# A change to a kernel

A Trainium2 kernel in raw Bass. Each change is traced through the code before it is run; then its result is given, and at the end why.

## The inputs

From the reference program:

~~~python
kernel_name = 'mk_perceiver_d1_seqx_r8_0be8db'
~~~

The reference program's inputs, by name, type and shape:

~~~text
x: float32 [1, 64, 512]
ctx_4096: float32 [1, 6272, 512]
L0_xattn_Wq: float32 [512, 4096]
L0_xattn_bq: float32 [4096]
L0_xattn_Wkv: float32 [512, 2048]
L0_xattn_bkv: float32 [2048]
L0_xattn_Wo: float32 [4096, 512]
L0_xattn_bo: float32 [512]
L0_attn_codes_attn: int32 [4, 512, 512]
L0_attn_scales_attn: float32 [4, 512, 8]
L0_attn_codes_gu: int32 [2, 1792, 512]
L0_attn_scales_gu: float32 [2, 1792, 8]
L0_attn_codes_down: int32 [512, 1792]
L0_attn_scales_down: float32 [512, 28]
L0_attn_lora_A_h: float32 [6, 16, 512]
L0_attn_lora_A_down: float32 [16, 1792]
L0_attn_lora_B_attn: float32 [4, 512, 16]
L0_attn_lora_B_gu: float32 [2, 1792, 16]
L0_attn_lora_B_down: float32 [512, 16]
L0_ffn_W_base: float32 [512, 512]
L0_ffn_b_base: float32 [512]
L0_ffn_enc0: float32 [32, 512]
L0_ffn_enc1: float32 [8, 512]
L0_ffn_coefs0: float32 [3, 512, 32]
L0_ffn_coefs1: float32 [3, 512, 8]
L0_ffn_mask0: bool [3, 512, 32]
L0_ffn_mask1: bool [3, 512, 8]
~~~

## The kernel

This version passes the check below. Parts that the changes do not touch are left out, as marked.

~~~python
from contextlib import ExitStack
import numpy as np
import concourse.bass as bass
from concourse import mybir
ALU = mybir.AluOpType
ACT = mybir.ActivationFunctionType
AX_X = mybir.AxisListType.X
F32 = mybir.dt.float32
F32R = mybir.dt.float32r
I32 = mybir.dt.int32
U16 = mybir.dt.uint16
U8 = mybir.dt.uint8
BF16 = mybir.dt.bfloat16
P = 128
HID = 512
KT = HID // P
TOK = 64
KEYS = 6272
D = 128
NKV = 8
G = 4
NH = NKV * G
ROWS = G * TOK
RT = ROWS // P
CT = 7
CHUNK = CT * P
NCH = KEYS // CHUNK
HALF = CHUNK // 2
SCALE = float(1.0 / np.sqrt(D))
FFN = 1792
FT = FFN // P
RANK = 16
R0, R1, NEXP = 32, 8, 3
RR = R0 + R1
QBLK = 64
NF4 = [-1.0, -0.6961928009986877, -0.5250730514526367, -0.39491748809814453, -0.28444138169288635,
       -0.18477343022823334, -0.09105003625154495, 0.0, 0.07958029955625534, 0.16093020141124725,
       0.24611230194568634, 0.33791524171829224, 0.44070982933044434, 0.5626170039176941,
       0.7229568362236023, 1.0]
TW = 512
def lines_above():
    return [(NF4[p + 1] - NF4[p], NF4[p] - (NF4[p + 1] - NF4[p]) * p) for p in (8, 10, 12, 14)]
def lines_below():
    slopes = [NF4[p] - NF4[p + 1] for p in (0, 2, 4)] + [(NF4[5] - NF4[7]) / 2.0]
    return [(a, -NF4[p] - a * p) for a, p in zip(slopes, (0, 2, 4, 6))]
LINES = lines_above() + lines_below()
ATT_TILES = 4 * KT
GU_COLS = 2 * FFN // TW
GU_TILES = KT * GU_COLS
NT = ATT_TILES + GU_TILES + FT
EXTRA = NT - NCH * NKV
PIECE = CHUNK // 4
PIECES = KT * (CHUNK // PIECE)
PT_TILES = 4
PLACES = 5
FIRST_WQ_PIECE = 5
def ctx_piece(s, pair, place):
    if s > 0:
        piece = PLACES * pair + place
    elif pair == 0:
        piece = (0, 1, PIECES, 2, 3)[place]
    else:
        piece = PLACES * pair + place - 1
    return piece if piece < PIECES and s < NCH - 1 else None
EPS = 1e-5
HIGHEST = 3.0e38
def split_matmuls(nc, out, hi, lo, rhi, rlo, start=True, stop=True):
    nc.tensor.matmul(out, hi, rhi, start=start, stop=False)
    nc.tensor.matmul(out, hi, rlo, start=False, stop=False)
    return nc.tensor.matmul(out, lo, rhi, start=False, stop=stop)
def wait_apart(eng, sem, value, passed):
    eng.wait_ge(sem, value)
    eng.sem_inc(passed, 1)
def perceiver_block(nc, x, ctx_t, wq, bq, wkv, bk, bv, wo, bo, codes, scales, lora_a, lora_a_down, lora_b,
                    lora_b_down, w_base, b_base, enc, coefs, mask, fourier, ident_in, out):
    with ExitStack() as top:
        def sem(name):
            return top.enter_context(nc.semaphore(name))
        where = {}
        def sb(stack, name, shape, dt):
            handle = stack.enter_context(nc.sbuf_tensor(name, shape, dt))
            where[name] = nc.sbuf_base - 4 * int(np.prod(shape[1:]))
            return handle
        def psum(stack, name, shape):
            return stack.enter_context(nc.psum_tensor(name, shape, F32))
        weights = nc.dram_tensor("expanded_weights", [NT - EXTRA, P, TW], F32).ap()
        ident = sb(top, "ident", [P, P], F32)
        acc = sb(top, "acc", [P, NKV, RT, D], F32)
        denom = sb(top, "denom", [P, NKV, RT], F32)
        mins = sb(top, "mins", [P, NKV, RT, 4], F32)
        bv_sb = sb(top, "bv_sb", [P, NKV], F32)
        phase1 = ExitStack()
        wkv_hi = sb(phase1, "wkv_hi", [P, KT, 2 * NKV * D], F32R)
        wkv_lo = sb(phase1, "wkv_lo", [P, KT, 2 * NKV * D], F32R)
        q_hi = sb(phase1, "q_hi", [P, NKV, ROWS], F32R)
        q_lo = sb(phase1, "q_lo", [P, NKV, ROWS], F32R)
        bk_sb = sb(phase1, "bk_sb", [P, NKV], F32)
        even_hi = sb(phase1, "ctx_even_hi", [P, KT, CHUNK], F32R)
        even_lo = sb(phase1, "ctx_even_lo", [P, KT, CHUNK], F32R)
        whole(nc, ctx_t, x, wq, bq, wkv, bk, bv, codes, scales, weights, wo, bo, lora_a, lora_a_down, lora_b, lora_b_down,
              w_base, b_base, enc, coefs, mask, fourier, ident_in, out, ident, acc, denom, mins, bk_sb, bv_sb, wkv_hi,
              wkv_lo, q_hi, q_lo, even_hi, even_lo, where, sem, sb, psum)
        phase1.close()
def whole(nc, ctx_t, x, wq, bq, wkv, bk, bv, codes, scales, weights, wo, bo, lora_a, lora_a_down, lora_b, lora_b_down,
          w_base, b_base, enc, coefs, mask, fourier, ident_in, out, ident, acc, denom, mins, bk_sb, bv_sb, wkv_hi,
          wkv_lo, q_hi, q_lo, even_hi, even_lo, where, sem, sb, psum):
    with ExitStack() as st:
        ctx_st = sb(st, "ctx_st", [P, PIECE], F32)
        ctx_hi = [even_hi, sb(st, "ctx_odd_hi", [P, KT, CHUNK], F32R)]
        ctx_lo = [even_lo, sb(st, "ctx_odd_lo", [P, KT, CHUNK], F32R)]
        v_hi = sb(st, "v_hi", [P, CT, 2 * D], F32R)
# ... lines 112 to 138 left out
        pt_psum, pt_rounded, pt_split = sem("pt_psum"), sem("pt_rounded"), sem("pt_split")
        o_psum, o_out, ot_psum, ot_added = sem("o_psum"), sem("o_out"), sem("ot_psum"), sem("ot_added")
        code_in, scale_in = sem("code_in"), sem("scale_in")
        code_narrow, offsets_ready = sem("code_narrow"), sem("offsets_ready")
# ... lines 143 to 146 left out
        NB = NCH * NKV
        ACT_LINES = ((2, 2), (5, 5), (1, 1), (4, 4))
        SPLIT_TILE = 4
        def value_tiles(i):
            if i in (0, NB - 2):
                return range(CT)
            if i in (1, NB - 1):
                return range(0)
            return range(SPLIT_TILE) if i % 2 == 0 else range(SPLIT_TILE, CT)
# ... lines 156 to 166 left out
        def v_use(s, h, t):
            return kv_number["v", (NKV * s + h) // 2, t]
        def k_use(s, h, c):
            return kv_number["k", NKV * s + h, c]
        LAST_KV = v_use(NCH - 1, NKV - 2, CT - 1)
        def v_bank(i, t):
            if i == NB - 2 and t >= SPLIT_TILE:
                return 1 - t % 2
            return t % 2
        LATE_QUERY = 6
        def query_place(h):
            return p_o[:, 0:TW // 2] if h < LATE_QUERY else p_ot[:, 0:TW // 2]
        def k_place(h, c):
            return p_s[:, 0, 0:HALF] if c == 0 else p_kv[:, h % 2, 0:HALF]
        def s_place(h, c, r):
            return p_s[:, r, 0:HALF] if c == 0 else p_kv[:, r if h % 2 == 0 else 1 - r, 0:HALF]
        RING_ODD = 6
        WB = RING_ODD + 4 * (NKV // 2)
        WO_SLOTS = NH // 2
        SLOTS = (NH + NT - EXTRA) // 2 + KT // 2
        ITEMS = SLOTS + KT // 2
        GU_FIRST = ATT_TILES
        GU_PAIRS = GU_COLS // 2
        GU_STEPS = GU_PAIRS + 1
        LAST = GU_COLS - 1
        UPPER = slice(TOK, 2 * TOK)
        LOWER = slice(0, TOK)
        FOUR = range(WO_SLOTS + 3 * KT // 2, WO_SLOTS + 3 * KT // 2 + KT // 2)
        AHEAD = ((0, 3), (3, 6), (6, 9), (9, 12), (12, 14), (14, 16), (16, 18), (18, 22))
        SUMMED = range(WO_SLOTS, WO_SLOTS + 3 * KT // 2)
        LAST_I = NB - 1
        def over(name, shape, place, skip=0):
            return nc.alloc_sbuf_tensor_at(name, shape, F32, offset=where[place] + skip)
        wkv_raw = over("wkv_raw", [P, KT, 2 * NKV * D], "wkv_lo")
        ctx_raw = over("ctx_raw", [P, KT, CHUNK], "ctx_even_lo")
# ... lines 202 to 217 left out
        ring_lo = over("ring_lo", [P, KT, 2 * NKV * D], "wkv_lo")
        def place_in_turn(place, tensors):
            got, skip = [], 0
            for name, shape in tensors:
                got.append(over(name, shape, place, skip))
                skip += -(-4 * int(np.prod(shape[1:])) // 32) * 32
            return got
# ... lines 225 to 245 left out
        WO_BANK, TURN_BANK, RANK_BANK, QKV_BANK, DOWN_BANK = 2, 3, 4, 5, 7
        GU_BANKS = (5, 6, 2)
# ... lines 248 to 263 left out
        HALF_COLS = [slice(i * TW // 2, (i + 1) * TW // 2) for i in range(2)]
        HALVES = (LOWER, UPPER)
# ... lines 266 to 275 left out
        def tile_quarters(n):
            m = n % WB
            if m < RING_ODD:
                return ring_odd[:, m].rearrange("p t (b c) -> p (t b) c", b=2)
            pair, which = divmod(m - RING_ODD, 4)
            slab = ring_hi if which % 2 == 0 else ring_lo
            first = (which // 2 * NKV + 2 * pair) * D
            return slab[:, :, first:first + 2 * D]
        def last_use(m):
            if m < RING_ODD:
                return v_use(NCH - 2, NKV - 2, CT - 1)
            pair, which = divmod(m - RING_ODD, 4)
            if which < 2:
                return k_use(NCH - 1, 2 * pair, 1)
            return v_use(NCH - 1, 2 * pair, CT - 1)
        def tile_of(n, j):
            return tile_quarters(n)[:, 2 * j:2 * j + 2]
        def as_quarters(bank):
            return bank.rearrange("p (b c) -> p b c", b=2)
        def tile_number(n, j):
            tile = 2 * n - NH - (KT if n > FOUR[-1] else 0)
            pair, k = divmod((tile - GU_FIRST) // 2, KT)
            if tile >= GU_FIRST and pair < GU_PAIRS:
                return GU_FIRST + 2 * KT * pair + KT * j + k
            return tile + j
        def tile_source(n, j):
# ... lines 302 to 308 left out
        SECOND_KEY = NKV
        def wkv_piece(slab, w):
            if w == 0 or w == SECOND_KEY:
                return slab[:, :, (w // NKV) * D:(w // NKV + 1) * D]
            first = (w % 2 * NKV + w // 2 * 2) * D
            return slab[:, :, first:first + 2 * D]
        def wkv_turn(w):
            return 2 if w == SECOND_KEY else w if w < 2 else w + 1
        FIRST_PARTS = ((0, 0, 1), (0, 1, 1), (1, 0, 2), (2, 0, 1), (2, 1, 1), (3, 0, 1), (3, 1, 1))
        FIRST_DONE = ((1, 2), (3, 3), (4, 5), (6, 7))
        def place_of(k):
            return 2 * (k % 2) + k // 2
        TURNS = ("z", "a", "y", "z2")
        def step(name):
            if name not in names:
                names[name] = sem(name)
            return names[name]
        block = st.enter_context(nc.Block())
        @block.sync
        def _(sp):
            def load_ctx(s, piece, first=False):
                if not first:
                    sp.wait_ge(ctx_split, PIECES * (s - 1) + piece)
                k, q = piece // 4, piece % 4
                sp.dma_start(ctx_st[:], ctx_t[s, k, :, q * PIECE:(q + 1) * PIECE]).then_inc(ctx_in, 16)
            def codes_of(n, first=False):
                if not first:
                    sp.wait_ge(code_narrow, n)
                sp.dma_start(code[:], codes[n]).then_inc(code_in, 16)
            def scales_of(n, first=False):
                if not first:
                    sp.wait_ge(scaled, n)
                for b in range(2):
                    sp.dma_start(scale[b * QBLK:(b + 1) * QBLK, :],
                                 scales[n, b].partition_broadcast(QBLK)).then_inc(scale_in, 16)
# ... lines 344 to 354 left out
            def tile_out(n):
                sp.wait_ge(scaled, n + 1)
                sp.dma_start(weights[n], slots[:, 3, :]).then_inc(weight_out, 16)
            def move_probs(i):
                if i > 0:
                    sp.wait_ge(pt_psum, 4 * i)
                for r in range(RT):
                    sp.wait_ge(exp_ready, 2 * i + 1 + r)
                    sp.dma_start(probs_r[:, r].bitcast(F32), probs[:, r]).then_inc(probs_moved, 16)
            def ring_slots(h):
                first, end = AHEAD[h]
                sp.wait_ge(kv_psum, max(last_use(m) for m in range(first, end)) + 1)
                for n in range(first, end):
                    load_slot(n)
            def load_wq(h):
                if h >= 2:
                    sp.wait_ge(q_psum, h - 1)
                sp.dma_start(wq_sb[h % 2][:], wq[:, :, h * TW:(h + 1) * TW]).then_inc(wq_in[h % 2], 16)
            def load_wkv(w):
                sp.dma_start(wkv_piece(wkv_raw, w), wkv_piece(wkv, w)).then_inc(wkv_in[w], 16)
# ... lines 375 to 387 left out
            def chunk(s, last):
                for pair in range(NKV // 2):
                    n = NKV * s + 2 * pair
                    start = n == 0
                    def load(place):
                        piece = ctx_piece(s, pair, place)
                        if piece is not None:
                            load_ctx(s + 1, piece, start and piece == 0)
                    end = last and pair == NKV // 2 - 1
                    if start:
                        load_wq(3)
# ... lines 399 to 427 left out
                    if last:
                        ring_slots(2 * pair)
                    if last and pair == 0:
                        for dst, src in ((co, coefs), (mk, mask)):
                            sp.dma_start(dst[:], src).then_inc(coef_in, 16)
# ... lines 433 to 436 left out
                    if end:
                        ring_slots(2 * pair + 1)
                        for dst, src in rows:
                            sp.dma_start(dst, src).then_inc(rows_in, 16)
# ... lines 441 to 451 left out
                    if last and not end:
                        ring_slots(2 * pair + 1)
            chunk(0, False)
            for s in range(1, NCH - 1):
# ... lines 456 to 469 left out
        def _(pool):
            def split_ctx(s, piece, half):
                n, k = PIECES * (s - 1) + piece, piece // 4
                keys = slice(piece % 4 * PIECE, (piece % 4 + 1) * PIECE)
                wait_apart(pool, ctx_rounded, n + 1, pool_passed)
                nc.gpsimd.tensor_tensor(ctx_lo[half][:, k, keys], ctx_st[:], ctx_hi[half][:, k, keys].bitcast(F32),
                                        ALU.subtract).then_inc(ctx_split, 1)
            def narrow(n, first=False):
                wait_apart(pool, code_in, 16 * (n + 1), pool_passed)
                if not first:
                    wait_apart(pool, act_lines, 4 * n, pool_passed)
                    wait_apart(pool, pool_lines, 4 * n, pool_passed)
                nc.gpsimd.tensor_copy(code16[:], code[:]).then_inc(code_narrow, 1)
            def line(j, slot):
                nc.gpsimd.tensor_scalar(slots[:, slot, :], code16[:], LINES[j][0], LINES[j][1], ALU.mult,
                                        ALU.add).then_inc(pool_lines, 1)
# ... lines 486 to 493 left out
            def last_lines(n):
                wait_apart(pool, merged, 6 * n + 2, pool_passed)
                line(7, 1)
                line(6, 3)
            def join(n):
# ... lines 499 to 505 left out
                if n == NB:
                    wait_apart(pool, w_used, WO_SLOTS + len(FOUR), pool_passed)
                place = slots[:, 3, :] if n < NB else extra[:, n - NB, :]
                nc.gpsimd.tensor_tensor(place, slots[:, 0, :], scale[:], ALU.mult).then_inc(scaled, 1)
            def sum_coefs():
                wait_apart(pool, coef_in, 32, pool_passed)
# ... lines 512 to 537 left out
            def chunk(s, par, last):
                for pair in range(NKV // 2):
                    n = NKV * s + 2 * pair
                    def split(place):
                        piece = ctx_piece(s, pair, place)
                        if piece is not None:
                            split_ctx(s + 1, piece, 1 - par)
                    if s == 0 and pair == 2:
                        wait_apart(pool, q_split, NKV, pool_passed)
                        nc.gpsimd.memset(acc[:, NKV // 2:NKV], 0.0).then_inc(cleared, 1)
                    if last and pair == 1:
                        sum_coefs()
                    end = last and pair == NKV // 2 - 1
                    last_lines(n)
                    narrow(n + 1)
                    split(0)
                    add_rowsum(n, 2 * pair)
                    split(1)
                    join(n)
# ... lines 557 to 560 left out
                    split(3)
                    add_rowsum(n + 1, 2 * pair + 1)
                    if end:
                        wait_apart(pool, kv_psum, LAST_KV + 1, pool_passed)
# ... lines 565 to 592 left out
        def _(pe):
            def project_keys(place, half, h, c, k):
                cols = slice(h * D, (h + 1) * D)
                keys = slice(c * HALF, (c + 1) * HALF)
                m = split_matmuls(nc, place, wkv_hi[:, k, cols], wkv_lo[:, k, cols],
                                  ctx_hi[half][:, k, keys], ctx_lo[half][:, k, keys],
                                  start=(k == 0), stop=(k == KT - 1))
                if k == KT - 1:
                    m.then_inc(kv_psum, 1)
            def turn_output(i):
                pe.wait_ge(o_out, i + 1)
                if i == 0:
                    pe.wait_ge(q_biased, NKV)
                else:
                    pe.wait_ge(ot_added, i)
                for r in range(RT):
                    m = nc.tensor.transpose(p_ot[:, r * D:(r + 1) * D], o_t[:, r * P:(r + 1) * P], ident[:])
                m.then_inc(ot_psum, 1)
            def turn_probs(i, c):
                if i < NB - 1:
                    pe.wait_ge(probs_moved, 32 * (i + 1))
                else:
                    pe.wait_ge(exp_ready, 2 * i + 2)
                if 4 * i + c >= 2:
                    pe.wait_ge(pt_split, 4 * i + c - 1)
                for t in range(2 * c, min(2 * c + 2, CT)):
                    for r in range(RT):
                        col = (t % 2) * ROWS + r * P
                        keys = slice(t * P, (t + 1) * P)
                        if i < NB - 1:
                            m = nc.tensor.transpose(p_t[:, c % 2, col:col + P].bitcast(F32R), probs_r[:, r, keys], ident_r[:])
                        else:
                            m = nc.tensor.transpose(p_t[:, c % 2, col:col + P], probs[:, r, keys], ident[:])
                m.then_inc(pt_psum, 1)
            def query_product(h):
                pe.wait_ge(wq_in[h % 2], 16 * (h // 2 + 1))
                if h >= LATE_QUERY:
                    pe.wait_ge(q_biased, h)
                elif h >= 1:
                    pe.wait_ge(q_out, h)
                for k in range(KT):
                    for i in range(2):
                        m = nc.tensor.matmul(query_place(h)[HALVES[i], :], xt[:, k], wq_sb[h % 2][:, k, HALF_COLS[i]],
                                             start=(k == 0), stop=(k == KT - 1))
                m.then_inc(q_psum, 1)
            def query_turn(h):
                pe.wait_ge(q_out, h + 1)
                if h >= 1:
                    pe.wait_ge(q_biased, h)
                for k in range(2):
                    m = nc.tensor.transpose(p_ot[:, ROWS + k * P:ROWS + (k + 1) * P], q_part[:, k * D:(k + 1) * D], ident[:])
                m.then_inc(q_turned, 1)
# ... lines 645 to 655 left out
            def value_tile(i, h, half, t):
                use = kv_number["v", i // 2, t]
                pe.wait_ge(scores_out, 4 * i + 4)
                pe.wait_ge(kv_split, use - 1)
                pair = h // 2 * 2
                cols = slice((NKV + pair) * D, (NKV + pair + 2) * D)
                for k in range(KT):
                    keys = slice(t * P, (t + 1) * P)
                    m = split_matmuls(nc, p_kv[:, v_bank(i, t), 0:2 * D], ctx_hi[half][:, k, keys],
                                      ctx_lo[half][:, k, keys], wkv_hi[:, k, cols], wkv_lo[:, k, cols],
                                      start=(k == 0), stop=(k == KT - 1))
                m.then_inc(kv_psum, 1)
            def weigh_values(i, first, last):
                if first == 0 and i > 0:
                    pe.wait_ge(o_out, i)
                pe.wait_ge(pt_split, 4 * i + (2 if last <= PT_TILES else 4))
                pe.wait_ge(kv_split, kv_number["v", i // 2, last - 1] + 1)
                d = slice((i % 2) * D, (i % 2 + 1) * D)
                for t in range(first, last):
                    m = split_matmuls(nc, p_o[:, 0:ROWS], v_hi[:, t, d], v_lo[:, t, d], pt_hi[:, t % PT_TILES],
                                      pt_lo[:, t % PT_TILES], start=(t == 0), stop=(t == CT - 1))
                if last == CT:
                    m.then_inc(o_psum, 1)
            used = [0]
            def next_slot():
                n = used[0]
                used[0] += 1
                pe.wait_ge(w_in[n % WB], 32 * (n // WB + 1))
                return n
# ... lines 685 to 691 left out
            def stream_apart(bank, lhs, first):
                n = next_slot()
                for j in range(2):
                    m = nc.tensor.matmul(as_quarters(bank[HALVES[j], :]), lhs, tile_of(n, j), start=first, stop=False)
                m.then_inc(w_used, 1)
            def turn(src, dst):
                for k in range(2):
                    m = nc.tensor.transpose(dst[:, k * P:(k + 1) * P], src[:, k * P:(k + 1) * P], ident[:])
                m.then_inc(step("turned"), 1)
            def mean_and_turn(n, src):
                pe.wait_ge(step("rows"), n + 1)
                nc.tensor.matmul(pb[RANK_BANK][:, 2 * P:2 * P + TOK], row_sums[:, n:n + 1].broadcast_to([P, P]),
                                 two_idents[:], start=True, stop=True).then_inc(step("mean_psum"), 1)
                turn(src, pb[TURN_BANK])
            def swap_moments(n):
                pe.wait_ge(step("moments"), n + 1)
                for i in range(2):
                    m = nc.tensor.matmul(pb[TURN_BANK][HALVES[i], 3 * P:3 * P + 6], ident[:, HALVES[1 - i]],
                                         stats[:, n, 0], start=True, stop=True)
                m.then_inc(step("swapped"), 1)
            def into_rank(dst, lhs, rhs, name):
                for k in range(len(lhs)):
                    m = nc.tensor.matmul(dst, lhs[k], rhs[k], start=(k == 0), stop=(k == len(lhs) - 1))
                m.then_inc(step(name), 1)
            wo_psum, qkv_psum, down_psum = pb[WO_BANK], pb[QKV_BANK], pb[DOWN_BANK]
            def turn_attention(h):
                pe.wait_ge(divided, h + 1)
                if h >= 2:
                    pe.wait_ge(attn_t, h - 1)
                for r in range(RT):
                    m = nc.tensor.transpose(pb[h % 2][:, r * P:(r + 1) * P], acc[:, h, r, :], ident[:])
                m.then_inc(attn_turned, 1)
            def add_low_rank(bank, lhs, rhs):
                for i in range(2):
                    m = nc.tensor.matmul(bank[HALVES[i], 0:TW // 2], lhs, rhs[:, HALF_COLS[i]], start=False, stop=True)
                return m
            def project_out(h, half=None):
                pe.wait_ge(attn_t, h + 1)
                for g in range(0, G, 2) if half is None else (2 * half,):
                    stream(wo_psum, [ot[:, h, (g + j) * TOK:(g + j + 1) * TOK] for j in range(2)], h + g == 0,
                           h == NKV - 1 and g == G - 2)
            def next_keys(i, h, half, c):
                nh, nhalf = (h + 1, half) if h + 1 < NKV else (0, 1 - half)
                if c == 0:
                    pe.wait_ge(scores_out, 4 * i + 1)
                else:
                    pe.wait_ge(scores_out, 4 * i + 4)
                    pe.wait_ge(kv_split, kv_number["k", i, 1] - 1)
                for k in range(KT):
                    project_keys(k_place(h, c), nhalf, nh, c, k)
            def first_block(h, half):
                scores(0, h)
                query_product(1)
                pe.wait_ge(wkv_split, wkv_turn(1) + 1)
                for t in value_tiles(0):
                    if t == 0:
                        query_turn(1)
                    if t == 2:
                        query_product(2)
                    if t == 4:
                        query_turn(2)
                    if t == 5:
                        query_product(3)
                    value_tile(0, h, half, t)
                query_turn(3)
                query_product(4)
                pe.wait_ge(wkv_split, wkv_turn(SECOND_KEY) + 1)
                next_keys(0, h, half, 0)
                query_turn(4)
                query_product(5)
                next_keys(0, h, half, 1)
            def block_work(s, h, half):
                i = NKV * s + h
                scores(i, h)
                if i == 1:
                    query_turn(5)
                    pe.wait_ge(ident_r_in, 16)
                if i == 2:
                    query_product(7)
                turn_probs(i - 1, 0)
                turn_probs(i - 1, 1)
                if s == 0 and h + 1 < NKV:
                    pe.wait_ge(wkv_split, wkv_turn((h + 1) // 2 * 2) + 1)
                if h + 1 == NKV:
                    pe.wait_ge(ctx_split, PIECES * (s + 1))
                next_keys(i, h, half, 0)
                if i == 2:
                    query_turn(7)
                weigh_values(i - 1, 0, SPLIT_TILE)
                turn_probs(i - 1, 2)
                turn_probs(i - 1, 3)
                if i > 2:
                    turn_output(i - 2)
                if s == 0 and h % 2 == 0:
                    pe.wait_ge(wkv_split, wkv_turn(h + 1) + 1)
                for t in value_tiles(i)[:SPLIT_TILE]:
                    value_tile(i, h, half, t)
                if i == 2:
                    turn_output(0)
                next_keys(i, h, half, 1)
                if i == 1:
                    query_product(6)
                weigh_values(i - 1, SPLIT_TILE, CT)
                if i == 1:
                    query_turn(6)
                for t in value_tiles(i)[SPLIT_TILE:]:
                    value_tile(i, h, half, t)
            def last_block():
                i = NB - 1
                scores(i, NKV - 1)
                turn_probs(i - 1, 0)
                turn_probs(i - 1, 1)
                turn_output(i - 2)
                pe.wait_ge(scores_out, 4 * NB)
                turn_attention(0)
                turn_attention(1)
                project_out(0)
                weigh_values(i - 1, 0, SPLIT_TILE)
                turn_probs(i - 1, 2)
                turn_probs(i - 1, 3)
                project_out(1)
                weigh_values(i - 1, SPLIT_TILE, CT)
                turn_attention(2)
                turn_probs(i, 0)
                turn_attention(3)
                project_out(2)
                turn_output(i - 1)
                turn_probs(i, 1)
                turn_attention(4)
                project_out(3)
                weigh_values(i, 0, SPLIT_TILE)
                turn_probs(i, 2)
                turn_probs(i, 3)
                project_out(4)
            pe.wait_ge(cleared, 1)
            for _ in range(8):
                nc.tensor.matmul(p_t[:, 0, 0:2 * P], acc[:, 0, 0, :], acc[:, 0, :, :].rearrange("p r d -> p (r d)"),
                                 start=True, stop=True)
            pe.wait_ge(wkv_split, 1)
            for k in range(KT):
                for c in range(2):
                    pe.wait_ge(first_split, FIRST_DONE[k][c])
                    project_keys(k_place(NKV - 1, c), 0, 0, c, k)
                if k == 0:
                    pe.wait_ge(ident_in_sb, 16)
                    pe.wait_ge(xhat_ready, 1)
                    for kx in range(KT):
                        t = nc.tensor.transpose(p_ot[:, kx * TOK:(kx + 1) * TOK], xhat[:, kx * P:(kx + 1) * P],
                                                ident[0:TOK, 0:TOK])
                    t.then_inc(xt_psum, 1)
            pe.wait_ge(xt_ready, 1)
            query_product(0)
            query_turn(0)
            first_block(0, 0)
            for s in range(NCH):
# ... lines 847 to 860 left out
            project_out(5, 0)
            turn_output(NB - 1)
            project_out(5, 1)
            project_out(6)
# ... lines 865 to 963 left out
                if n == 3:
                    turn_gated(GU_PAIRS)
            low_down(0, FT - EXTRA)
            pe.wait_ge(step("h_t"), GU_STEPS)
            low_down(FT - EXTRA, FT).then_inc(step("low_d"), 1)
            pe.wait_ge(scaled, NT)
            for e in range(EXTRA):
                for i in range(2):
                    nc.tensor.matmul(down_psum[HALVES[i], 0:TW // 2], ht[:, FT - EXTRA + e],
                                     extra[:, e, HALF_COLS[i]], start=False, stop=False)
            pe.wait_ge(late_in, 16 * len(late))
            pe.wait_ge(step("e_d"), 1)
            add_low_rank(down_psum, e_d[:], lb_d[:]).then_inc(step("d_psum"), 1)
            mean_and_turn(1, xb)
            z2ts = [z2t[:, place_of(k)] for k in range(KT)]
            pe.wait_ge(step("copied"), TURNS.index("z2") + 1)
            for k in range(KT):
                for i in range(2):
                    m = nc.tensor.matmul(pb[RANK_BANK][i * TOK:i * TOK + RR, 0:TOK], en[:, k], z2ts[k], start=(k == 0),
                                         stop=(k == KT - 1))
            m.then_inc(step("low_f"), 1)
            swap_moments(1)
            for n in range(KT // 2):
                stream(wo_psum, z2ts[2 * n:2 * n + 2], n == 0)
            pe.wait_ge(step("e_f"), 1)
            pe.wait_ge(step("folded_out"), 1)
            for i in range(2):
                rank_rows = slice(i * TOK, i * TOK + RR)
                m = nc.tensor.matmul(wo_psum[HALVES[i], 0:TW // 2], e_f[rank_rows, :], w_four[rank_rows, :], start=False,
                                     stop=True)
            m.then_inc(step("f_psum"), 1)
        @block.scalar
        def _(act):
            def round_kv(use, dst, src, bias=None):
                act.wait_ge(kv_psum, use + 1)
                nc.scalar.activation(dst, src, ACT.Identity, bias=0.0 if bias is None else bias).then_inc(kv_rounded, 1)
            def round_keys(i, h, c):
                nh = (h + 1) % NKV
                round_kv(kv_number["k", i, c], k_hi[:, c * HALF:(c + 1) * HALF], k_place(h, c), bk_sb[:, nh:nh + 1])
            def round_values(i, t):
                round_kv(kv_number["v", i // 2, t], v_hi[:, t], p_kv[:, v_bank(i, t), 0:2 * D])
            def round_probs(i, c):
                act.wait_ge(pt_psum, 4 * i + c + 1)
                n, at = min(2, CT - 2 * c), 2 * c % PT_TILES
                nc.scalar.activation(pt_hi[:, at:at + n, :].rearrange("p t q -> p (t q)"),
                                     p_t[:, c % 2, 0:n * ROWS], ACT.Copy).then_inc(pt_rounded, 1)
            def output_out(i):
                act.wait_ge(o_psum, i + 1)
                nc.scalar.activation(o_t[:], p_o[:, 0:ROWS], ACT.Copy).then_inc(o_out, 1)
            def round_ctx(s, h, par, place):
                piece = ctx_piece(s, h // 2, place)
                if piece is None:
                    return
                if s == 0 and piece == FIRST_WQ_PIECE:
                    act.wait_ge(q_split, NKV)
                act.wait_ge(ctx_in, 16 * (PIECES * s + piece + 1))
                keys = slice(piece % 4 * PIECE, (piece % 4 + 1) * PIECE)
                nc.scalar.activation(ctx_hi[1 - par][:, piece // 4, keys], ctx_st[:], ACT.Copy).then_inc(ctx_rounded, 1)
            def lines(n, first=0, last=4):
                act.wait_ge(code_narrow, n + 1)
                for k, (j, slot) in enumerate(ACT_LINES[first:last], first):
                    if n >= 1:
                        if k < 3:
                            act.wait_ge(merged, 6 * (n - 1) + 3 + k)
                        else:
                            act.wait_ge(joined, n)
                    nc.scalar.activation(slots[:, slot, :], code16[:], ACT.Identity, bias=offsets[:, k:k + 1],
                                         scale=LINES[j][0]).then_inc(act_lines, 1)
            def load_table(function, place):
                nc.scalar.activation(spare[:, place:place + 1], ident[:, 0:1], function)
            def root(n):
                act.wait_ge(step("variance"), n + 1)
                nc.scalar.activation(mv[:, n, 3:4], mv[:, n, 2:3], ACT.Sqrt).then_inc(step("deviation"), 1)
            def divide(h):
                act.wait_ge(inverted, h + 1)
                act.wait_ge(ot_added, (NCH - 1) * NKV + h + 1)
                for r in range(RT):
                    m = nc.scalar.activation(acc[:, h, r, :], acc[:, h, r, :], ACT.Copy, scale=denom[:, h, r:r + 1])
                m.then_inc(divided, 1)
            def query_out(h):
                act.wait_ge(q_psum, h + 1)
                if h >= 1:
                    act.wait_ge(q_turned, h)
                nc.scalar.activation(q_part[:], query_place(h), ACT.Copy).then_inc(q_out, 1)
            def round_first(k, c, n):
                act.wait_ge(first_in[k], 16)
                keys = slice(c * HALF, (c + n) * HALF)
                nc.scalar.activation(even_hi[:, k, keys], ctx_raw[:, k, keys], ACT.Copy).then_inc(first_rounded, 1)
            def round_wkv(w):
                act.wait_ge(wkv_in[w], 16)
                nc.scalar.activation(wkv_piece(wkv_hi, w), wkv_piece(wkv_raw, w), ACT.Copy).then_inc(wkv_rounded, 1)
            def weigh(i, h, half, r):
                now = 0 if half else 3
                if r == 0:
                    act.wait_ge(max_ready, i + 1)
                    nc.scalar.activation(alpha[:, h % 4, :], drop, ACT.Exp).then_inc(alpha_ready, 1)
                nc.scalar.activation(probs[:, r, :], probs[:, r, :], ACT.Exp, bias=mins[:, h, r, now:now + 1],
                                     scale=-1.0, accum_out=rowsum[:, h % 4, r:r + 1]).then_inc(exp_ready, 1)
            def first_block():
                query_out(1)
                weigh(0, 0, 0, 0)
                round_values(0, 0)
                weigh(0, 0, 0, 1)
                for t in range(1, CT):
                    if t in (2, 5):
                        query_out(2 if t == 2 else 3)
                    round_values(0, t)
                    if t == 2:
                        round_ctx(0, 0, 0, 0)
                    if t == 3:
                        round_wkv(SECOND_KEY)
                    if t == 4:
                        round_wkv(2)
                query_out(4)
                round_keys(0, 0, 0)
                query_out(5)
                round_ctx(0, 0, 0, 1)
                round_keys(0, 0, 1)
                lines(1)
            def block_work(s, h, half, last):
                i = NKV * s + h
                if i >= 2:
                    output_out(i - 2)
                round_probs(i - 1, 0)
                round_probs(i - 1, 1)
                if i == 2:
                    query_out(7)
                weigh(i, h, half, 0)
                weigh(i, h, half, 1)
                round_keys(i, h, 0)
                if h % 2 == 0:
                    round_ctx(s, h, half, 0)
                round_probs(i - 1, 2)
                round_probs(i - 1, 3)
                if i == 1:
                    round_wkv(3)
                if h % 2 == 1:
                    round_ctx(s, h, half, 3)
                for n, t in enumerate(value_tiles(i)[:SPLIT_TILE]):
                    round_values(i, t)
                    if n == 1 and i < NKV - 2:
                        round_wkv(h + 2)
                    elif n == 1:
                        lines(i + 1, 0, 1)
                    if n == 2:
                        lines(i + 1, 0 if i < NKV - 2 else 1, 2)
                    if h % 2 == 0 and n == 2:
                        round_ctx(s, h, half, 1)
                if i == 1:
                    lines(i + 1, 0, 2)
                round_keys(i, h, 1)
                if i == 1:
                    query_out(6)
                for t in value_tiles(i)[SPLIT_TILE:]:
                    round_values(i, t)
                round_ctx(s, h, half, 2 if h % 2 == 0 else 4)
                if last and h >= 2:
                    divide(h - 2)
                lines(i + 1, 2, 4)
            def last_block():
                i = NB - 1
                output_out(i - 2)
                round_probs(i - 1, 0)
                round_probs(i - 1, 1)
                weigh(i, NKV - 1, 0, 0)
                weigh(i, NKV - 1, 0, 1)
                round_probs(i - 1, 2)
                round_probs(i - 1, 3)
                divide(NKV - 3)
                output_out(i - 1)
                for c in range(2):
                    round_probs(i, c)
                divide(NKV - 2)
                for c in range(2, 4):
                    round_probs(i, c)
            act.dma_start(wkv_piece(wkv_raw, 0), wkv_piece(wkv, 0)).then_inc(wkv_in[0], 16)
            for k in (1, 3):
                act.dma_start(ctx_raw[:, k], ctx_t[0, k]).then_inc(first_in[k], 16)
            act.dma_start(wkv_piece(wkv_raw, SECOND_KEY), wkv_piece(wkv, SECOND_KEY)).then_inc(wkv_in[SECOND_KEY], 16)
            round_wkv(0)
            act.wait_ge(var_ready, 1)
            nc.scalar.activation(mv0[:, 3:4], mv0[:, 2:3], ACT.Sqrt).then_inc(std_ready, 1)
            for k, c, n in FIRST_PARTS:
                round_first(k, c, n)
            act.wait_ge(offsets_ready, 1)
            nc.scalar.activation(alpha[:, 3, 0:1], offsets[:, 0:1], ACT.Exp)
            act.wait_ge(vecs_in, 48)
            for c in range(2):
                round_keys(-1, NKV - 1, c)
            round_wkv(1)
            query_out(0)
            lines(0)
            first_block()
# ... lines 1157 to 1165 left out
            root(0)
            act.wait_ge(w_used, WO_SLOTS + len(FOUR))
            nc.scalar.activation(w_four[:], pb[DOWN_BANK][:, 0:TW // 2], ACT.Copy, scale=0.5).then_inc(step("folded_out"), 1)
            load_table(ACT.Exp, 1)
            lines(NB + 1)
            for c in range(GU_STEPS):
                w = 2 * P if c < GU_PAIRS else P
                act.wait_ge(step("gu_psum"), c + 1)
                if c >= 2:
                    act.wait_ge(step("one_plus"), c - 1)
                nc.scalar.activation(gate[:, c % 2, 0, 0:w], pb[GU_BANKS[c % 3]][:, 0:w], ACT.Exp,
                                     scale=-1.0).then_inc(step("exp_gate"), 1)
            load_table(ACT.Sqrt, 2)
            root(1)
            act.wait_ge(step("final"), 1)
            act.dma_start(out[:, HALF_COLS[1]], res[UPPER, :]).then_inc(step("stored"), 16)
        @block.vector
        def _(dve):
# ... lines 1184 to 1190 left out
            def split_keys(i, h, c):
                nh, keys = (h + 1) % NKV, slice(c * HALF, (c + 1) * HALF)
                split_kv(kv_number["k", i, c], k_lo[:, keys], k_place(h, c), k_hi[:, keys], bk_sb[:, nh:nh + 1])
            def split_values(i, t):
                split_kv(kv_number["v", i // 2, t], v_lo[:, t], p_kv[:, v_bank(i, t), 0:2 * D], v_hi[:, t])
            def split_probs(i, c):
                dve.wait_ge(pt_rounded, 4 * i + c + 1)
                n, at = min(2, CT - 2 * c), 2 * c % PT_TILES
                nc.vector.tensor_tensor(pt_lo[:, at:at + n, :].rearrange("p t q -> p (t q)"),
                                        p_t[:, c % 2, 0:n * ROWS],
                                        pt_hi[:, at:at + n, :].rearrange("p t q -> p (t q)").bitcast(F32),
                                        ALU.subtract).then_inc(pt_split, 1)
            def add_output(i, h):
                dve.wait_ge(alpha_ready, i + 1)
                dve.wait_ge(ot_psum, i + 1)
                par = h % 4
                for r in range(RT):
                    m = nc.vector.scalar_tensor_tensor(acc[:, h, r, :], acc[:, h, r, :], alpha[:, par, r:r + 1],
                                                       p_ot[:, r * D:(r + 1) * D], ALU.mult, ALU.add)
                m.then_inc(ot_added, 1)
# ... lines 1211 to 1226 left out
            def larger(slot, other):
                nc.vector.tensor_tensor(slots[:, slot, :], slots[:, slot, :], slots[:, other, :], ALU.max).then_inc(merged, 1)
            def larger_or_zero(slot, other):
                nc.vector.scalar_tensor_tensor(slots[:, slot, :], slots[:, slot, :], 0.0, slots[:, other, :], ALU.max,
                                               ALU.max).then_inc(merged, 1)
            def merge(n, k):
                if k == 0:
                    dve.wait_ge(pool_lines, 4 * n + 1)
                    dve.wait_ge(act_lines, 4 * n + 3)
                    larger_or_zero(0, 1)
                elif k == 1:
                    dve.wait_ge(pool_lines, 4 * n + 2)
                    larger(2, 3)
                elif k == 2:
                    dve.wait_ge(merged, 6 * n + 2)
                    larger(0, 2)
                elif k == 3:
                    dve.wait_ge(act_lines, 4 * n + 4)
                    larger_or_zero(4, 5)
                elif k == 4:
                    dve.wait_ge(pool_lines, 4 * n + 4)
                    larger(3, 1)
                else:
                    dve.wait_ge(merged, 6 * n + 5)
                    larger(4, 3)
            def invert(h):
                dve.wait_ge(denom_summed, (NCH - 1) * NKV + h + 1)
                nc.vector.reciprocal(denom[:, h, :], denom[:, h, :]).then_inc(inverted, 1)
            def attention_t(h):
                dve.wait_ge(attn_turned, h + 1)
                nc.vector.tensor_scalar(ot[:, h, :], pb[h % 2][:, 0:ROWS], bv_sb[:, h:h + 1], None,
                                        ALU.add).then_inc(attn_t, 1)
            pairs = KT // 2
            def sum_quarters(n):
                return qkv_sum[:, 2 * n:2 * n + 2].rearrange("p t (b c) -> p (t b) c", b=2)
# ... lines 1262 to 1273 left out
            def sum_rows(n, dst, bank, other):
                nc.vector.scalar_tensor_tensor(dst[:], bank[:, 0:TW // 2], 1.0, other[:], ALU.mult, ALU.add,
                                               accum_out=row_sums[:, n:n + 1]).then_inc(step("rows"), 1)
# ... lines 1277 to 1294 left out
            def inverse(n):
                dve.wait_ge(step("deviation"), n + 1)
                nc.vector.reciprocal(mv[:, n, 2:3], mv[:, n, 3:4]).then_inc(step("inverse"), 1)
            def turned(name, dst, bank):
                dve.wait_ge(step("turned"), TURNS.index(name) + 1)
                nc.vector.tensor_copy(dst[:], bank[:, 0:KT * TOK].rearrange("p (k t) -> p k t", k=KT)).then_inc(
                    step("copied"), 1)
            def finish_query(h):
                dve.wait_ge(q_turned, h + 1)
                if h >= 1:
                    dve.wait_ge(q_split, h)
                for i in range(2):
                    m = nc.vector.tensor_tensor(q_f[:, i * P:(i + 1) * P].rearrange("p (k t) -> p k t", k=2),
                                                p_ot[:, ROWS:2 * ROWS].rearrange("p (k i t) -> p k i t", k=2, i=2)[:, :, i],
                                                bq_sb[:, G * h + 2 * i:G * h + 2 * i + 2].unsqueeze(2).broadcast_to(
                                                    [P, 2, TOK]), ALU.add)
                m.then_inc(q_biased, 1)
                dve.wait_ge(q_biased, h + 1)
                nc.vector.tensor_copy(q_hi[:, h], q_f[:]).then_inc(q_rounded, 1)
                dve.wait_ge(q_rounded, h + 1)
                nc.vector.tensor_tensor(q_lo[:, h], q_f[:], q_hi[:, h].bitcast(F32), ALU.subtract).then_inc(q_split, 1)
            def split_first(part, k, c, n):
                dve.wait_ge(first_rounded, part + 1)
                keys = slice(c * HALF, (c + n) * HALF)
                nc.vector.tensor_tensor(even_lo[:, k, keys], ctx_raw[:, k, keys], even_hi[:, k, keys].bitcast(F32),
                                        ALU.subtract).then_inc(first_split, 1)
            def split_wkv(w):
                dve.wait_ge(wkv_rounded, wkv_turn(w) + 1)
                nc.vector.tensor_tensor(wkv_piece(wkv_lo, w), wkv_piece(wkv_raw, w), wkv_piece(wkv_hi, w).bitcast(F32),
                                        ALU.subtract).then_inc(wkv_split, 1)
            def first_block():
                score_stats(0, 0, 0)
                for t in range(CT):
                    split_values(0, t)
                    if t < 6:
                        merge(0, t)
                    if t in (1, 3, 6):
                        finish_query({1: 1, 3: 2, 6: 3}[t])
                    if t == 3:
                        split_wkv(SECOND_KEY)
                    if t == 4:
                        split_wkv(2)
                split_keys(0, 0, 0)
                finish_query(4)
                split_keys(0, 0, 1)
            def block_work(s, h, half, last):
                i = NKV * s + h
                score_stats(i, h, half)
                split_probs(i - 1, 0)
                split_probs(i - 1, 1)
                merge(i, 0)
                if i == 1:
                    finish_query(5)
                merge(i, 1)
                split_keys(i, h, 0)
                merge(i, 2)
                if i == 2:
                    finish_query(7)
                split_probs(i - 1, 2)
                split_probs(i - 1, 3)
                if i == 1:
                    split_wkv(3)
                if i == 6:
                    dve.wait_ge(cleared, 2)
                if i > 2:
                    add_output(i - 2, (h - 2) % NKV)
                if last and h >= 2:
                    invert(h - 2)
                tiles = value_tiles(i)[:SPLIT_TILE]
                for n in range(3):
                    if n < len(tiles):
                        split_values(i, tiles[n])
                    merge(i, 3 + n)
                if 1 < i < NKV - 2:
                    split_wkv(h + 2)
                for t in tiles[3:]:
                    split_values(i, t)
                split_keys(i, h, 1)
                if i == 1:
                    finish_query(6)
                if i == 2:
                    add_output(0, 0)
                for t in value_tiles(i)[SPLIT_TILE:]:
                    split_values(i, t)
            def last_block():
                i = NB - 1
                score_stats(i, NKV - 1, 0)
                split_probs(i - 1, 0)
                split_probs(i - 1, 1)
                attention_t(0)
                attention_t(1)
                add_output(i - 2, NKV - 3)
                invert(NKV - 3)
                merge(i, 0)
                merge(i, 1)
                split_probs(i - 1, 2)
                split_probs(i - 1, 3)
                merge(i, 2)
                merge(i, 3)
                attention_t(2)
                split_probs(i, 0)
                attention_t(3)
                add_output(i - 1, NKV - 2)
                invert(NKV - 2)
                split_probs(i, 1)
                attention_t(4)
                merge(i, 4)
                split_probs(i, 2)
                split_probs(i, 3)
                merge(i, 5)
            dve.wait_ge(x_in, 16)
            nc.vector.bn_stats(stats0[:], x_in_sb[:]).then_inc(ln_step, 1)
            dve.wait_ge(ln_step, 1)
            nc.vector.bn_aggr(mv0[:, 0:2], stats0[:]).then_inc(ln_step, 1)
            dve.wait_ge(ln_step, 2)
            nc.vector.tensor_scalar(mv0[:, 2:3], mv0[:, 1:2], EPS, None, ALU.add).then_inc(var_ready, 1)
            split_wkv(0)
            dve.wait_ge(std_ready, 1)
            nc.vector.reciprocal(mv0[:, 2:3], mv0[:, 3:4]).then_inc(ln_step, 1)
            dve.wait_ge(ln_step, 3)
            nc.vector.tensor_scalar(xhat[:], x_in_sb[:], mv0[:, 0:1], mv0[:, 2:3], ALU.subtract,
                                    ALU.mult).then_inc(xhat_ready, 1)
            for part, (k, c, n) in enumerate(FIRST_PARTS):
                split_first(part, k, c, n)
                if part == 2:
                    dve.wait_ge(xt_psum, 1)
                    nc.vector.tensor_copy(xt[:], p_ot[:, 0:KT * TOK].rearrange("p (k t) -> p k t", k=KT)).then_inc(
                        xt_ready, 1)
            dve.wait_ge(vecs_in, 48)
            for c in range(2):
                split_keys(-1, NKV - 1, c)
            finish_query(0)
            split_wkv(1)
            dve.wait_ge(cleared, 1)
# ... lines 1429 to 1535 left out
def kernel(**inputs):
# ... lines 1537 to 1541 left out
    def k_tiles(m):
        return m.reshape(-1, P, m.shape[1]).transpose(1, 0, 2)
    def weight_tiles(m):
        o, i = m.shape
        return m.T.reshape(i // P, P, o // TW, TW).transpose(0, 2, 1, 3).reshape(-1, P, TW)
    def scale_tiles(m):
        o, b = m.shape
        return m.T.reshape(b // 2, 2, o // TW, TW).transpose(0, 2, 1, 3).reshape(-1, 2, TW)
    def all_tiles(f, att, gate_up, down):
        both = gate_up.reshape(2, GU_COLS, TW // 2, -1).transpose(1, 0, 2, 3).reshape(GU_COLS, TW, -1)
        return _np.concatenate([f(m) for m in att] + [f(m) for m in both] + [f(down)])
# ... lines 1553 to 1586 left out
    for name, m in laid.items():
        m = _np.ascontiguousarray(m)
        arrays[f"in_{name}"] = m
        args.append(nc.dram_tensor(f"in_{name}", m.shape, _mybir.dt.from_np(m.dtype), kind="ExternalInput").ap())
    args.append(nc.dram_tensor("out_x", (TOK, HID), _mybir.dt.float32, kind="ExternalOutput").ap())
# ... lines 1592 to 1595 left out
~~~

## The check

Each version is built for the chip and then run in the instruction-level simulator with its race detector on. The run must end, and the outputs must be finite and agree with the reference within bounds. A version can fail by a data race, a semaphore race, a deadlock, NaN or inf, wrong values, a read of memory that it has not written, or a refusal by the build. The simulator fills memory that was never written with NaN and refuses most reads of bytes that still belong to an earlier tile.

## Change 1, to the kernel above

~~~diff
--- before.py
+++ after.py
@@ -767,7 +767,7 @@
                     query_turn(5)
                     pe.wait_ge(ident_r_in, 16)
                 if i == 2:
-                    query_product(7)
+                    query_turn(6)
                 turn_probs(i - 1, 0)
                 turn_probs(i - 1, 1)
                 if s == 0 and h + 1 < NKV:
@@ -776,7 +776,7 @@
                     pe.wait_ge(ctx_split, PIECES * (s + 1))
                 next_keys(i, h, half, 0)
                 if i == 2:
-                    query_turn(7)
+                    query_product(7)
                 weigh_values(i - 1, 0, SPLIT_TILE)
                 turn_probs(i - 1, 2)
                 turn_probs(i - 1, 3)
@@ -787,13 +787,13 @@
                 for t in value_tiles(i)[:SPLIT_TILE]:
                     value_tile(i, h, half, t)
                 if i == 2:
-                    turn_output(0)
+                    query_turn(7)
                 next_keys(i, h, half, 1)
                 if i == 1:
                     query_product(6)
                 weigh_values(i - 1, SPLIT_TILE, CT)
-                if i == 1:
-                    query_turn(6)
+                if i == 2:
+                    turn_output(0)
                 for t in value_tiles(i)[SPLIT_TILE:]:
                     value_tile(i, h, half, t)
             def last_block():
@@ -1086,13 +1086,13 @@
                     output_out(i - 2)
                 round_probs(i - 1, 0)
                 round_probs(i - 1, 1)
-                if i == 2:
-                    query_out(7)
                 weigh(i, h, half, 0)
                 weigh(i, h, half, 1)
                 round_keys(i, h, 0)
                 if h % 2 == 0:
                     round_ctx(s, h, half, 0)
+                if i == 2:
+                    query_out(7)
                 round_probs(i - 1, 2)
                 round_probs(i - 1, 3)
                 if i == 1:
@@ -1349,7 +1349,7 @@
                 split_keys(i, h, 0)
                 merge(i, 2)
                 if i == 2:
-                    finish_query(7)
+                    finish_query(6)
                 split_probs(i - 1, 2)
                 split_probs(i - 1, 3)
                 if i == 1:
@@ -1370,9 +1370,8 @@
                 for t in tiles[3:]:
                     split_values(i, t)
                 split_keys(i, h, 1)
-                if i == 1:
-                    finish_query(6)
                 if i == 2:
+                    finish_query(7)
                     add_output(0, 0)
                 for t in value_tiles(i)[SPLIT_TILE:]:
                     split_values(i, t)
~~~

### Trace

1. The hunks, in order.
- PE, `i == 2`, after `scores`: `query_product(7)` becomes `query_turn(6)`. This touches `p_ot[:, ROWS:2*ROWS]`, `q_part` and `q_turned`.
- PE, after `next_keys(i, h, half, 0)`: `query_turn(7)` becomes `query_product(7)`. This touches `p_ot[:, 0:256]` and `q_psum`.
- PE, after the first value tiles: `turn_output(0)` becomes `query_turn(7)`. At the end of the block, `query_turn(6)` at `i == 1` is replaced by `turn_output(0)` at `i == 2`.
- ACT, block 2: `query_out(7)` moves behind `weigh`, `round_keys(2, 2, 0)` and `round_ctx` place 0.
- DVE, block 2: `finish_query(7)` after `merge(i, 2)` becomes `finish_query(6)`.
- DVE, end of block: `finish_query(6)` at `i == 1` goes away. At `i == 2`, `finish_query(7)` stands after `split_keys(i, h, 1)` and before `add_output(0, 0)`.

2. Does `query_turn(6)` find its input? It waits for `q_out` 7 and `q_biased` 6. ACT issues `query_out(6)` in block 1 after `round_keys(1, 1, 1)`; it waits for `q_psum` 7, from `query_product(6)` at `i == 1`, and `q_turned` 6, from `query_turn(5)` at the head of block 1. All of these stand earlier on their queues. `q_part` is overwritten next by `query_out(7)`, which waits for `q_turned` 7. The buffer is ordered.

3. Can `query_product(7)` disturb the shared `p_ot` bank? The Trainium skill's PSUM page says that two engines in one bank and quadrant collide even at different columns. `query_product(7)` waits for `q_biased` 7, so the `p_ot` read in `finish_query(6)` is over. `query_out(6)` ended before `query_turn(6)`, through `q_out` 7. No overlap remains here.

4. Does that new wait on `q_biased` 7 close a cycle? DVE reaches `finish_query(6)` after `split_probs(1, 0)`, `split_probs(1, 1)`, three merges and `split_keys(2, 2, 0)`. PE has already issued `turn_probs(1, 0)`, `turn_probs(1, 1)` and `next_keys(2, 2, half, 0)`. ACT now rounds those keys before `query_out(7)`, so it is not stuck behind `q_psum` 8. This part advances: `q_biased` reaches 7 and `q_split` 7.

5. Does `query_turn(7)` get its input? `query_out(7)` waits for `q_psum` 8 and `q_turned` 7, both available by then. `query_turn(7)` stands after value tiles 0 to 3 of block 2. `value_tile` waits for `kv_split >= use - 1`, so tile 3 needs the splits through tile 1, which DVE can make from ACT's rounds of tiles 0 and 1. PE can reach `query_turn(7)`.

6. Who waits for query 7 to be finished? On ACT, `round_ctx` has `if s == 0 and piece == FIRST_WQ_PIECE: act.wait_ge(q_split, NKV)`, that is, piece 5 and `q_split` 8. In `ctx_piece(0, pair, place)` with `pair = 1`, the piece is `5 * 1 + place - 1`: places 0 to 4 give pieces 4 to 8. Piece 5 is place 1.
ACT calls place 1 by `if h % 2 == 0 and n == 2: round_ctx(s, h, half, 1)`. In block 2, `value_tiles(2)` is `range(4)`, so the call comes after `round_values(2, 2)` and before `round_values(2, 3)`.

7. Can `q_split` reach 8 while ACT stands there? The eighth increment is the last instruction of `finish_query(7)`. On DVE it now follows, in block 2, `split_values` of tiles 0, 1 and 2 with merges 3 to 5, `split_wkv(4)`, `split_values(2, 3)` and `split_keys(2, 2, 1)`.
`split_wkv(4)` needs `wkv_rounded` 6, met by ACT's `round_wkv(4)` at `n == 1`, so DVE passes it. `split_values(2, 3)` subtracts `v_hi[:, 3]`, whose writer is ACT's `round_values(2, 3)`, and `split_keys(2, 2, 1)` subtracts the second half of `k_hi`, written by `round_keys(2, 2, 1)`. Both stand behind ACT's blocked wait.
The body of `split_kv` is left out, but it is handed the use number and the rounded tensor, and `kv_rounded` is counted for such a consumer. No other printed line waits on `kv_rounded`.

8. Before the change, `finish_query(7)` stood after `merge(2, 2)`, ahead of every value split of block 2. It needed only `q_turned` 8, so ACT's wait could be met. Now ACT waits for DVE's `finish_query(7)`, and DVE waits for ACT's `round_values(2, 3)`. The skill calls ACT and DVE strict FIFO, so neither can pass its head.

9. The other places: `turn_output(0)` waits for `o_out` 1 and `q_biased` 8, and `add_output(0, 0)` follows `finish_query(7)`. Their order over `p_ot` is sound, but they are never reached. ACT's wait on `q_split` also keeps pieces 5 and later from being rounded, so Pool's `split_ctx` stalls too.

10. Forecast: the cycle is fixed by queue order and constants, on every schedule, in block 2 of chunk 0. No earlier race appears in the printed lines. The run should stop in a deadlock between ACT and DVE.

Verdict before the run: it deadlocks (chance of passing: 3 in 100).

### Result

The version deadlocked.

~~~text
DeadlockException: Deadlock detected!
simulate(): machine quiescent with 11 timeline(s) still parked — deadlock:
  Core 0: ACT waits for DVE, DVE waits for ACT.
  Core 0: ACT is stuck at I-12163 (EventSemaphore, just before kernel.py:1021): q_split (Sem177) is 7 and must be >= 8. DVE I-14567 (TensorTensor, kernel.py:1315) would add 1, but comes 6 instructions after I-14557, where DVE is stuck.
  Core 0: DVE is stuck at I-14557 (TensorTensor, kernel.py:1187): kv_rounded (Sem104) is 17 and must be >= 18. ACT I-12166 (Activation, kernel.py:999) would add 1, but comes 2 instructions after I-12163, where ACT is stuck; 290 more instructions would add to it.
  Core 0: PL is stuck at I-1310 (EventSemaphore, just before kernel.py:475): ctx_rounded (Sem101) is 5 and must be >= 6. ACT I-12164 (Activation, kernel.py:1021) would add 1, but comes 1 instruction after I-12163, where ACT is stuck; 90 more instructions would add to it.
  Core 0: PE is stuck at I-4066 (Matmult, kernel.py:609): q_biased (Sem175) is 7 and must be >= 8. DVE I-14563 (TensorTensor, kernel.py:1307) would add 1, but comes 4 instructions after I-14557, where DVE is stuck.
  Core 0: SP is stuck at I-182 (DMACopy, kernel.py:333): ctx_
~~~

## Trying a fix

Steps 6 to 8: `q_split` stays 7, `kv_rounded` 17. `finish_query(7)` must precede `split_values(2, 3)`; `query_turn(7)` needs only tile 1's split. Also, `turn_output(0)` behind `weigh_values(1, 4, 7)` lets `o_psum` 2 release `output_out(1)` over `o_t` while it is read; it must precede that product.

~~~diff
--- before.py
+++ after.py
@@ -792,7 +792,7 @@
                 if i == 1:
                     query_product(6)
-                weigh_values(i - 1, SPLIT_TILE, CT)
                 if i == 2:
                     turn_output(0)
+                weigh_values(i - 1, SPLIT_TILE, CT)
                 for t in value_tiles(i)[SPLIT_TILE:]:
                     value_tile(i, h, half, t)
@@ -1368,9 +1368,10 @@
                 if 1 < i < NKV - 2:
                     split_wkv(h + 2)
+                if i == 2:
+                    finish_query(7)
                 for t in tiles[3:]:
                     split_values(i, t)
                 split_keys(i, h, 1)
                 if i == 2:
-                    finish_query(7)
                     add_output(0, 0)
                 for t in value_tiles(i)[SPLIT_TILE:]:
~~~

DVE now needs only ACT's rounds of tiles 0 to 2 before `finish_query(7)`, so `q_split` reaches 8 and ACT goes on. `turn_output(0)` finds `q_biased` 8, and `o_psum` 2 again follows its reads of `o_t`. The risk is PE waiting longer ahead of `weigh_values`, or an overlay in left-out lines; `add_output(0, 0)` keeps its place behind `split_keys(2, 2, 1)`, whose product PE issues first. A pass is likely. Chance of passing: 88 in 100.

The patched version passed the check.

The pass confirms the cure of the deadlock; that `o_t` would have raced alone was not tested, and the patched version was not run on a chip. Two places of the change are given up. "needs only" and "needs only ACT's rounds" are false: `query_turn(7)` also needs `q_out` 8, `split_wkv(4)` needs `round_wkv(4)`. Neither "must" is strict: piece 5 could be rounded later, or `output_out(1)` wait for `ot_psum`.

## Why change 1 failed

The rule is in-order issue, which the Trainium skill's PSUM page gives for ScalarE and VectorE: a wait may not need work queued behind it. Before the change, finishing query 7 needed no value split of block 2.

For `o_t`, a count shows only work ordered before its increment. PE's old order put the transposes ahead of the product that signals `o_psum`, which protected the buffer.

A chip would hang too, since these are the kernel's own semaphore waits.

The trace in hindsight. The forecast was right. Steps 6 and 7 decided it.

Step 9, "they are never reached", is false for `turn_output(0)`: it holds PE's one printed wait for `q_biased` 8, where PE is stuck; `add_output(0, 0)` is not reached. The step checked `p_ot` and left out `o_t`, where the change opens a likely race (not run) that the patched version closes.

Step 8, "It needed only `q_turned` 8", is false: `finish_query(7)` also waits for `q_split` 7. Step 4 calls the wait on `q_biased` 7 new, which is false: `query_product(7)` had that wait before the change, and what moved is its place and those of `query_turn(6)` and `finish_query(6)`.

Step 7 rested on the left-out body of `split_kv`; the message settles it with DVE's wait on `kv_rounded`. Step 9's Pool stall is confirmed by Pool's wait on `ctx_rounded`.

To carry over. When a producer is moved later on an in-order engine queue, list every wait on its semaphore and check whether the instructions now ahead of it need work queued behind one of those waits. When a consumer moves past a signal that used to imply its completion, recheck the buffer it reads.
